# A change to a kernel

A Trainium2 kernel in Tile. Each change is traced through the code before it is run; then its result is given, and at the end why.

## The inputs

The reference program's inputs, by name, type and shape:

~~~text
x: float32 [4, 512, 128]
ctx_1024: float32 [4, 77, 128]
mask_1x1xSxS2_ik1: int32 [1, 1, 512, 77]
mask_BxS2_bf1: bool [4, 77]
L0_attn_W_charge: float32 [1, 128]
L0_attn_b_charge: float32 [1]
L0_attn_W_shell: float32 [64, 128]
L0_attn_b_shell: float32 [64]
L0_attn_omega: float32 [32, 64]
L0_attn_rff_bias: float32 [32]
L0_attn_W_combine: float32 [64, 320]
L0_attn_W_v: float32 [128, 128]
L0_attn_b_v: float32 [128]
L0_attn_W_out: float32 [128, 128]
L0_attn_b_out: float32 [128]
L0_attn_log_temp: float32 []
L0_xattn_w_q: float32 [128, 128]
L0_xattn_w_k: float32 [128, 128]
L0_xattn_w_v: float32 [128, 128]
L0_xattn_w_o: float32 [128, 128]
L0_ffn_W_r: float32 [128, 128]
L0_ffn_W_k: float32 [128, 128]
L0_ffn_W_v: float32 [128, 128]
L0_ffn_mu_r: float32 [128]
L0_ffn_mu_k: float32 [128]
L1_attn_w_qkv: float32 [384, 128]
L1_attn_w_proj: float32 [128, 128]
L1_attn_b_proj: float32 [128]
L1_xattn_W: float32 [128, 256]
L1_xattn_b: float32 [128]
L1_ffn_ln_g: float32 [128]
L1_ffn_ln_b: float32 [128]
L1_ffn_router_w: float32 [128, 8]
L1_ffn_up_W: float32 [8, 128, 512]
L1_ffn_up_b: float32 [8, 512]
L1_ffn_down_W: float32 [8, 512, 128]
L1_ffn_down_b: float32 [8, 128]
L1_ffn_spec0_W: float32 [2, 512, 512]
L1_ffn_spec0_b: float32 [2, 512]
L1_ffn_ln0_g: float32 [2, 512]
L1_ffn_ln0_b: float32 [2, 512]
L1_ffn_spec1a_W: float32 [2, 512, 256]
L1_ffn_spec1a_b: float32 [2, 256]
L1_ffn_spec1b_W: float32 [2, 256, 512]
L1_ffn_spec1b_b: float32 [2, 512]
L1_ffn_ln1_g: float32 [2, 512]
L1_ffn_ln1_b: float32 [2, 512]
L1_ffn_spec2_W: float32 [2, 512, 512]
L1_ffn_spec2_b: float32 [2, 512]
L2_attn_Wq: float32 [128, 128]
L2_attn_bq: float32 [128]
L2_attn_Wk: float32 [128, 128]
L2_attn_bk: float32 [128]
L2_attn_Wv: float32 [128, 128]
L2_attn_bv: float32 [128]
L2_attn_Wo: float32 [128, 128]
L2_attn_bo: float32 [128]
L2_xattn_g_x: float32 [128]
L2_xattn_b_x: float32 [128]
L2_xattn_g_l: float32 [128]
L2_xattn_b_l: float32 [128]
L2_xattn_w_q: float32 [128, 512]
L2_xattn_w_kv: float32 [128, 1024]
L2_xattn_w_out: float32 [512, 128]
L2_xattn_g_o: float32 [128]
L2_xattn_b_o: float32 [128]
L2_ffn_clip_x: float32 [1]
L2_ffn_clip_down: float32 [1]
L2_ffn_w_gate: float32 [352, 128]
L2_ffn_w_up: float32 [352, 128]
L2_ffn_w_down: float32 [128, 352]
L3_attn_w_qkv: float32 [384, 128]
L3_attn_w_proj: float32 [128, 128]
L3_xattn_Wq: float32 [128, 128]
L3_xattn_bq: float32 [128]
L3_xattn_Wk: float32 [128, 128]
L3_xattn_bk: float32 [128]
L3_xattn_Wv: float32 [128, 128]
L3_xattn_bv: float32 [128]
L3_xattn_Wo: float32 [128, 128]
L3_xattn_bo: float32 [128]
L3_ffn_router_w: float32 [8, 128]
L3_ffn_experts_bias: float32 [8]
L3_ffn_w1: float32 [8, 128, 256]
L3_ffn_w3: float32 [8, 128, 256]
L3_ffn_w2: float32 [8, 256, 128]
L3_ffn_sw1: float32 [1, 128, 256]
L3_ffn_sw3: float32 [1, 128, 256]
L3_ffn_sw2: float32 [1, 256, 128]
~~~

## The kernel

This version passes the check below. Parts that the changes do not touch are left out, as marked.

~~~python
import math
from contextlib import ExitStack, contextmanager
import numpy as np
import concourse.bass as bass
import concourse.tile as tile
from concourse import mybir
from concourse.masks import make_identity
F32 = mybir.dt.float32
F32R = mybir.dt.float32r
BF16 = mybir.dt.bfloat16
I32 = mybir.dt.int32
U8 = mybir.dt.uint8
# ... lines 13 to 15 left out
PSUM = bass.MemoryType.PSUM
DRAM = bass.MemoryType.DRAM
B, N, D, L = 4, 512, 128, 77
# ... lines 19 to 21 left out
CAP1 = (512, 256, 256, 1024, 512, 512, 256, 1536)
def T(a):
    return np.ascontiguousarray(np.asarray(a).T)
def layout(i):
    A = {}
# ... lines 27 to 36 left out
        A[name] = np.ascontiguousarray(np.concatenate([np.asarray(p) for p in parts], axis=1))
# ... lines 38 to 49 left out
    wo = np.asarray(i["L2_xattn_w_out"]).reshape(4, 128, D).transpose(1, 0, 2).reshape(128, 4 * D)
    pack("w_x2", [i["L2_xattn_w_q"], i["L2_xattn_w_kv"], wo])
# ... lines 52 to 57 left out
    for k, nm in (("s0", "spec0_W"), ("s1a", "spec1a_W"), ("s1b", "spec1b_W"), ("s2", "spec2_W"), ("dn", "down_W")):
        w = np.asarray(i["L1_ffn_" + nm])
        e, f, g = w.shape
# ... lines 61 to 69 left out
    def col(nm, v):
# ... lines 71 to 76 left out
        names[nm] = (sum(q.shape[1] for q in cols), k)
        cols.append(c.T)
# ... lines 79 to 104 left out
    def row(nm, v):
        v = np.asarray(v).reshape(1, -1)
        rn[nm] = (sum(q.shape[1] for q in rows), v.shape[1])
        rows.append(v)
# ... lines 109 to 127 left out
class K:
    def __init__(self, tc, A, names, rn, ctx):
        self.tc, self.nc, self.A, self.names, self.rn, self.ctx = tc, tc.nc, A, names, rn, ctx
        self.uid = 0
        p = lambda **k: ctx.enter_context(tc.tile_pool(**k))
        self.cp = p(name="const", bufs=1)
        self.sp = p(name="state", bufs=1)
        self.wk, self.mm, self.ne = None, self.mm1, 8
        self.dr = p(name="dr", bufs=1, space=DRAM)
    def nm(self, s="t"):
        self.uid += 1
        return f"{s}_{self.uid}"
# ... lines 140 to 147 stand in the diff
    def st(self, shape, tag, dt=F32, bufs=None):
        kw = {} if bufs is None else {"bufs": bufs}
        return self.sp.tile(list(shape), dt, tag=tag, name=self.nm(tag), **kw)
    def et(self):
        return self.w([128, N], "e", bufs=self.ne)
    def ring(self):
        r = (self.sm, self.sx, self.pa, self.sm, self.ot, self.sx, self.sm, self.mm1)
        self.rpos = getattr(self, "rpos", -1) + 1
        return r[self.rpos % 8]()
    def mm1(self):
        return self.ps.tile([128, 512], F32, tag="mm", name=self.nm("mm"), bufs=self.nb["mm"])
    def pa(self):
        return self.ps.tile([128, 512], F32, tag="pa", name=self.nm("pa"), bufs=self.nb["pa"])
    def sm(self):
        return self.ps.tile([128, 512], F32, tag="sm", name=self.nm("sm"), bufs=self.nb["sm"])
    def sx(self):
        return self.ps.tile([128, 512], F32, tag="sx", name=self.nm("sx"), bufs=self.nb["sx"])
    def ot(self):
        return self.ps.tile([128, 512], F32, tag="ot", name=self.nm("ot"), bufs=self.nb["ot"])
    def dram(self, shape, dt, tag, bufs=1):
        return self.dr.tile(list(shape), dt, tag=tag, name=self.nm(tag), bufs=bufs)
    def col(self, nm, p=128, j=0):
        o, k = self.names[nm]
        return self.cols[:p, o + j : o + j + 1]
    def row(self, nm):
        o, k = self.rn[nm]
        return self.rows[:, o : o + k]
    def rowb(self, nm, t):
        o, k = self.rn[nm]
        return self.rows[:, o : o + k].unsqueeze(1).to_broadcast([128, t, k])
    def setup(self):
        nc, A = self.nc, self.A
# ... lines 180 to 185 left out
        self.cols = self.c(A["cols"].shape)
        nc.sync.dma_start(self.cols, A["cols"])
        self.rows = self.c([128, A["rows"].shape[1]])
        nc.sync.dma_start(self.rows, A["rows"].to_broadcast([128, A["rows"].shape[1]]))
# ... lines 190 to 202 left out
    def load(self, nm, tag=None):
        t = self.t1(self.A[nm].shape)
        self.nc.scalar.dma_start(t, self.A[nm])
        return t
# ... lines 207 to 212 left out
    def norm_stats(self, y, n, w, p=128):
        nc = self.nc
        s6 = self.w([128, 4, 6], "s6", bufs=3)[:p, :n]
        mv = self.w([128, 4, 2], "mv", bufs=3)[:p, :n]
        for t in range(n):
            nc.vector.bn_stats(s6[:, t], y[:, t])
            nc.vector.bn_aggr(mv[:, t], s6[:, t])
# ... lines 220 to 242 left out
    def residual(self, b, p, bias=None, last=False):
# ... lines 244 to 250 left out
        nc.vector.tensor_tensor(y, p.rearrange("p (t d) -> p t d", d=D), x, ALU.add)
        yield
        yield from self.finish(b, y, last)
    def tok_out(self, lhsT, w):
        p = self.mm()
        for t in range(NT):
# ... lines 257 to 262 stand in the diff
            with self.tc.tile_pool(name="p_" + name, bufs=1, space=PSUM, reuse_waits="tile") as q:
# ... lines 264 to 323 stand in the diff
                self.mm = self.mm1
    def l0_attn_prep(self):
        nc, A = self.nc, self.A
        self.wa0 = self.load("w_a0")
        self.om4 = self.load("om4")
        self.wcm = self.t1([128, 3, 64])
# ... lines 330 to 352 left out
    def l0_attn(self):
# ... lines 354 to 356 left out
        def one(b):
# ... lines 358 to 421 left out
            for t in range(NT):
# ... lines 423 to 436 left out
                eT = self.w([128, N], "eT")
                nc.scalar.copy(eT[:, :n], p[:, :n])
                yield
                po = self.mm()
                for c in range(t + 1):
                    nc.tensor.matmul(po[:, :128], v[:, c], eT[:, c * 128 : (c + 1) * 128], start=(c == 0), stop=(c == t))
# ... lines 443 to 449 stand in the diff
        self.stk = [(self.t1([128, 8, N], BF16), self.t1([128, 8, nz, N], BF16)) for _ in range(nslot)]
        self.va = [self.t1([128, NT, 128 // dk, 32]) for _ in range(2)]
        one2 = float(np.array([0x3F803F80], np.uint32).view(np.float32)[0])
        for i, (q, k) in enumerate(self.stk):
            if nz == 1:
                nc.vector.memset(k[96:128].bitcast(F32), one2)
            else:
                nc.vector.memset(q[32:64].bitcast(F32), 0.0)
            for z in range(nz if nz == 2 else 0):
                nc.vector.memset(k[64 - 64 * z : 128 - 64 * z, :, z].bitcast(F32), 0.0)
                nc.vector.memset(k[64 * z + 32 : 64 * z + 64, :, z].bitcast(F32), one2)
            if i < 2:
                nc.gpsimd.memset(self.va[i], 0.0)
                nc.gpsimd.memset(self.va[i][:, :, :, dk : dk + 1], 1.0)
        self.nitem = 0
# ... lines 465 to 468 left out
    def stack(self, dst, f, dk, n, tag, rev):
        nc = self.nc
        H = 128 // dk
# ... lines 472 to 478 left out
        sc = self.dram([H, 3, dk, n], BF16, tag + "d", bufs=3)
# ... lines 480 to 490 left out
    def max_rows(self, m, q, dk, parts):
        nc = self.nc
        nz = 2 if dk == 8 else 1
        H = 8 * nz
        mT = self.sm()
        for t in range(NT):
            nc.tensor.transpose(mT[:H, t * 128 : (t + 1) * 128], m[:, t], self.ident)
        rest = mT[:H]
        for i in range(parts):
            c = self.w([16, N], f"mrow{i}", BF16)[:H]
# ... lines 501 to 504 left out
            if i + 1 < parts:
                r = self.w([16, N], f"mrest{i}", bufs=1)[:H]
                nc.vector.tensor_tensor(r, rest, c, ALU.subtract)
                rest = r
    def row_max(self, q, k, nk, parts, mask=None):
# ... lines 510 to 512 left out
        for t in range(NT):
            ts = slice(t * 128, (t + 1) * 128)
            for h0 in range(0, 8, hb):
                hs = min(hb, 8 - h0)
                ps = [self.sm() for _ in range(2)]
                for z in range(2):
                    if mask is not None:
                        nc.tensor.matmul(ps[z][:, : hs * nk], mask[0][:, ts], mask[1][:, : hs * nk], start=True, stop=False)
                for i in range(hs):
                    for z in range(2):
                        nc.tensor.matmul(
                            ps[z][:, i * nk : (i + 1) * nk],
                            q[: 64 * z + 48, h0 + i, ts],
# ... lines 526 to 536 left out
    def weigh(self, o, q, k, nk, parts, va, mask=None):
# ... lines 538 to 540 left out
        for g in range(0, 16, 4):
            ot = self.ot()
            for ci, (c, kn) in enumerate(kcs):
                es = []
                for h in range(g, g + 4):
                    s = self.sx()
# ... lines 547 to 551 left out
                    es.append(e)
# ... lines 553 to 564 left out
    def normalize(self, ot, o, g, dk):
# ... lines 566 to 568 left out
        p = self.transpose4(os.rearrange("p (t k) -> p t k", t=NT), self.pa).rearrange("p (t j k) -> p t j k", t=NT, j=4)
# ... lines 570 to 582 left out
    def values(self, va, lhsT, w, nk, dk, bias=None):
        nc = self.nc
        H = 128 // dk
        p = self.pa()
# ... lines 587 to 591 left out
        pv = p[:kn, : n * 128].rearrange("p (c h d) -> p c h d", c=n, h=H)
# ... lines 593 to 595 left out
        else:
            o_, k_ = self.rn[bias]
            for ci in range(n):
                nc.vector.tensor_tensor(dst[:, ci], pv[:, ci], self.rows[:kn, o_ : o_ + k_].rearrange("p (h d) -> p h d", h=H), ALU.add)
    def l0_xattn(self):
        nc, A = self.nc, self.A
        w = self.load("w_x0")
# ... lines 603 to 607 left out
        ones = self.t1([L, 128])
        nc.vector.memset(ones, 1.0)
        p = self.mm()
        nc.tensor.matmul(p, ones, mf, start=True, stop=True)
        some = self.t1([128, N])
# ... lines 613 to 618 left out
        nc.vector.tensor_scalar(some, some, RT8, None, op0=ALU.mult)
        idr = idr.rearrange("p i k -> p (i k)")
        st = {}
        def a(b):
            q, k, va = st[b] = self.take()
            p = self.pa()
# ... lines 625 to 629 left out
            p = self.pa()
# ... lines 631 to 636 left out
        def m(b):
            q, k, va = st[b]
            self.values(va, self.cT[:, b], w[:, 256:384], L, 8)
            yield from self.row_max(q, k, L, 2, (mb, idr))
        def c(b):
            q, k, va = st[b]
            st[b] = o = self.w([128, NT, 128], "on")
            yield from self.weigh(o, q, k, L, 2, va, mb)
        def d(b):
            p = self.tok_out(self.headsT(st[b]), w[:, 384:512])
            yield
            yield from self.residual(b, p)
        return (a, 3), (m, 9), (c, 8), (d, 4)
    def l0_ffn(self):
        nc = self.nc
        w = self.load("w_f0")
# ... lines 653 to 655 left out
        def c(b):
            xT = self.xT[b]
            xs = []
            for j, n in enumerate(("mur", "muk")):
# ... lines 660 to 662 left out
                xs.append(a)
# ... lines 664 to 679 left out
            yield from self.finish(b, y)
        return None, None, None, (c, 6)
    def l1_attn(self):
        nc = self.nc
        w = self.load("w_a1")
        st = {}
        def a(b):
            q, k, va = st[b] = self.take()
            for dst, o, sc, tag, rev in ((k, 128, 1.0, "k", True), (q, 0, RT8, "q", False)):
                p = self.pa()
# ... lines 690 to 695 left out
        def m(b):
            q, k, va = st[b]
            self.values(va, self.xT[b], w[:, 256:384], N, 8)
            yield from self.row_max(q, k, N, 2)
        def c(b):
            q, k, va = st[b]
            st[b] = o = self.w([128, NT, 128], "on")
            yield from self.weigh(o, q, k, N, 2, va)
        def d(b):
            p = self.tok_out(self.headsT(st[b]), w[:, 384:512])
            yield
            yield from self.residual(b, p, "bp1")
        return (a, 5), (m, 33), (c, 20), (d, 4)
    def l1_xattn(self):
        nc, A = self.nc, self.A
        w = self.load("w_x1")
        bx = self.t1([1, D])
        nc.scalar.dma_start(bx, A["b1x"])
        one = self.t1([1, 128])
        nc.vector.memset(one, 1.0)
# ... lines 716 to 724 left out
        def c(b):
            p = self.mm()
            for t in range(NT):
                ts = slice(t * 128, (t + 1) * 128)
                nc.tensor.matmul(p[:, ts], self.xT[b][:, ts], w[:, 0:128], start=True, stop=False)
                nc.tensor.matmul(p[:, ts], one, cb[:, b], start=False, stop=True)
            yield from self.residual(b, p)
        return None, None, None, (c, 4)
    def route_init(self):
        nc = self.nc
        self.rt = self.c(self.A["w_rt"].shape)
# ... lines 736 to 752 left out
        for c in range(v.shape[0]):
# ... lines 754 to 803 left out
    def after(self, i, j, sync=True):
# ... lines 805 to 809 left out
    def scatter(self, rows, ix, key, done):
        nc = self.nc
        for t in range(NT):
            for a in range(2):
# ... lines 814 to 822 left out
                done.append(i)
# ... lines 824 to 833 left out
    def l1_route(self):
        nc = self.nc
        self.w1, self.p1, self.sc1 = [None] * B, [None] * B, []
        def d(b):
# ... lines 838 to 853 left out
            self.p1[b] = self.places(b, sel)
            yield
            self.scatter(z, self.p1[b], "s1", self.sc1)
            yield
        return None, None, None, (d, 5)
    def weights1(self, e):
        nc, A = self.nc, self.A
        kd, a = e % 4, e // 4
        W = {"up": self.w([128, 512], "wup"), "dn": self.w([128, 4, D], "wdn"), "db": self.w([128, D], "wdb")}
        nc.sync.dma_start(W["up"], A["m_up"][e])
        if kd < 3:
            W["sp"] = self.w([128, 4, 512], "wsp")
            if kd == 1:
                W["sa"] = self.w([128, 4, 256], "wsa", bufs=1)
                nc.sync.dma_start(W["sa"], A["m_s1a"][a])
                nc.sync.dma_start(W["sp"][:, :2], A["m_s1b"][a])
            else:
                nc.sync.dma_start(W["sp"], A[f"m_s{kd}"][a])
        if kd < 2:
            W["sb"] = self.w([128, 512], "wsb")
            nc.sync.dma_start(W["sb"], A["s0b" if kd == 0 else "s1bb"][a : a + 1].to_broadcast([128, 512]))
        nc.sync.dma_start(W["dn"], A["m_dn"][e])
        nc.sync.dma_start(W["db"], A["dnb"][e : e + 1].to_broadcast([128, D]))
        return W
    def expert1(self, e, W, rows, n, done=()):
# ... lines 879 to 892 left out
        for f in range(4):
            p = self.mm()
            nc.tensor.matmul(p[:, :n], W["up"][:, f * 128 : (f + 1) * 128], xT, start=True, stop=True)
            t = self.w([128, N], f"h1_{f}")[:, :n]
            nc.scalar.activation(t, p[:, :n], AF.Gelu, bias=self.col("upb", 128, e * 4 + f))
            h.append(t)
            yield
        if kd in (1, 2):
            h2 = []
            for g in range(4 if kd == 2 else 2):
                p = self.mm()
                for f in range(4):
                    nc.tensor.matmul(p[:, :n], W["sp" if kd == 2 else "sa"][:, f, g * 128 : (g + 1) * 128], h[f], start=f == 0, stop=f == 3)
# ... lines 906 to 908 left out
                h2.append(t)
                yield
            h = h2
        if kd < 2:
            y = self.w([128, NT, 512], "y1")
            s6 = self.w([128, 4, 6], "s6", bufs=3)
            mv = self.w([128, 4, 2], "mv", bufs=3)
            for t in range(tn):
                p = self.mm()
                for f in range(len(h)):
                    nc.tensor.matmul(p, h[f][:, t * 128 : (t + 1) * 128], W["sp"][:, f], start=f == 0, stop=f == len(h) - 1)
                nc.vector.tensor_tensor(y[:, t], p, W["sb"], ALU.add)
                nc.vector.bn_stats(s6[:, t], y[:, t])
                nc.vector.bn_aggr(mv[:, t], s6[:, t])
# ... lines 923 to 928 left out
            for g in range(4):
# ... lines 930 to 936 left out
                h2.append(t)
# ... lines 938 to 940 left out
        for t in range(tn):
            for g in range(4):
                nc.tensor.matmul(p[:, t * 128 : (t + 1) * 128], h[g][:, t * 128 : (t + 1) * 128], W["dn"][:, g], start=g == 0, stop=g == 3)
        o = self.w([128, NT, D], "eo")[:, :tn]
        nc.vector.tensor_tensor(
            o, p[:, :n].rearrange("p (t d) -> p t d", t=tn), W["db"].unsqueeze(1).to_broadcast([128, tn, D]), ALU.add
        )
        nc.sync.dma_start(rows, o)
        yield
    def rows_of(self, e, o, n):
# ... lines 951 to 973 stand in the diff
            nc.vector.memset(lim[:, e : e + 1], float(CAP1[e]))
        ov = self.t1([1, 8])
        nc.vector.tensor_tensor(ov, cnt, lim, ALU.subtract)
        st = self.t1([1, 16], I32)
        nc.gpsimd.iota(st, pattern=[[128, 16]], base=0, channel_multiplier=0)
        sf = self.t1([1, 16])
# ... lines 980 to 986 left out
        nc.vector.tensor_reduce(mx, ov, AX.X, ALU.max)
        nc.vector.tensor_copy(oi[:, 8:9], mx)
        some = nc.values_load(oi[:, 8:9], min_val=0, max_val=16)
        with tc.If(some > 0):
            for e in range(8):
                We = self.weights1(e)
# ... lines 993 to 1000 stand in the diff
        w = self.w1[b]
        y = self.w([128, NT, D], "y")
        for t in range(NT):
            nc.vector.scalar_tensor_tensor(y[:, t], g[:, t, 0], w[:, t, 0:1], self.xk[b][:, t], op0=ALU.mult, op1=ALU.add)
            nc.vector.scalar_tensor_tensor(y[:, t], g[:, t, 1], w[:, t, 1:2], y[:, t], op0=ALU.mult, op1=ALU.add)
# ... lines 1006 to 1012 stand in the diff
        ebd = [self.t1([128, 4, NT, 128]) for _ in range(2)]
        for e in ebd:
            nc.gpsimd.memset(e, 0.0)
        bq = self.t1([128, 1])
# ... lines 1017 to 1022 stand in the diff
                nc.tensor.matmul(p, w[:, o : o + 128], self.xT[b], start=True, stop=True)
                f = self.w([128, N], "f")
                nc.scalar.activation(f, p, AF.Identity, bias=bias, scale=sc)
                yield
                self.stack(dst, f, dk, N, tag, rev)
                yield
        def m(b):
            q, k, va = st[b]
            self.values(va, self.xT[b], w[:, 256:384], N, dk, "bv2")
            m = self.w([128, NT, H], "nmax2")
            for h0 in range(0, H, 2):
                p = self.sm().rearrange("p (i t k) -> p i t k", i=2, t=NT)
# ... lines 1035 to 1045 left out
        def c(b):
            q, k, va = st[b]
            st[b] = o = self.w([128, NT, 128], "on")
            for g in (0, 4):
                e = ebd[g // 4]
                for j0 in (0, 2):
                    s = self.sx().rearrange("p (i t k) -> p i t k", i=2, t=NT)
# ... lines 1053 to 1077 left out
                            start=True,
                            stop=True,
                            tile_position=(0, 32 * j),
                        )
                self.normalize(ot, o, g, dk)
                yield
        def d(b):
# ... lines 1085 to 1101 stand in the diff
        r = self.rstd(mv[:, :, 1], B, p=L)
        for b in range(B):
            nc.vector.tensor_scalar(ck[:, b], ck[:, b], mv[:, b, 0:1], r[:, b : b + 1], op0=ALU.subtract, op1=ALU.mult)
# ... lines 1105 to 1111 stand in the diff
        )
        mk = self.t1([1, B * L], U8)
        nc.scalar.dma_start(mk, A["cmask"])
# ... lines 1115 to 1131 stand in the diff
            t = (self.t1([128, 2, N], F32R), self.t1([65, 2, N], F32R), self.t1([128, 2, NP], F32R), self.t1([65, 2, NP], F32R))
            sl.append(t)
            f1 = self.w([128, 2 * NP], "f1", bufs=1)
            nc.vector.memset(f1[64:65], 1.0)
            nc.vector.tensor_copy(t[3][64:65].rearrange("p h n -> p (h n)"), f1[64:65])
        kvs, vs, outs, sums = {}, {}, {}, {}
        def a(j):
            b, i = j // 4, j % 4
            if i == 0:
# ... lines 1141 to 1146 left out
                p = self.transpose4(z, self.pa)
                kv = self.w([128, NP], "kv", bufs=1)
                nc.scalar.activation(kv[:, :N], p, AF.Identity, bias=self.col("bl"), scale=self.col("gl"))
                nc.gpsimd.tensor_copy(kv[:, N:], cn[:, b])
                kvs[b] = kh, kl = self.w([128, NP], "kvh", F32R), self.w([128, NP], "kvl", F32R)
                self.split_r(kh, kl, kv, nc.vector)
# ... lines 1153 to 1155 left out
            three = ((wh, kh), (wl, kh), (wh, kl))
# ... lines 1157 to 1159 left out
            p = self.pa()
# ... lines 1161 to 1170 left out
            for c in (slice(0, N), slice(N, NP)):
                n = c.stop - c.start
                p = self.pa()
# ... lines 1174 to 1184 left out
            if i == 0:
                v = vs[b] = self.w([128, 5, 512], "v2")
                for c in range(5):
                    kn = 128 if c < 4 else L + 1
                    p = self.pa()
# ... lines 1190 to 1194 left out
        def m(j):
# ... lines 1196 to 1198 left out
            for hh in range(2):
                for t in range(NT):
                    ts = slice(t * 128, (t + 1) * 128)
                    p = self.sm()
                    nc.tensor.matmul(p, Q1[:, hh, ts], K1[:, hh, :N], start=True, stop=True)
                    nc.vector.tensor_reduce(m[:, 0, hh, t : t + 1], p, AX.X, ALU.max, negate=True)
                    yield
                p = self.sm()[:, : NT * (L + 1)].rearrange("p (t k) -> p t k", t=NT)
                for t in range(NT):
                    ts = slice(t * 128, (t + 1) * 128)
                    nc.tensor.matmul(p[:, t], Q1[:, hh, ts], K1[:, hh, N:], start=True, stop=False)
                    nc.tensor.matmul(p[:, t], one, mrow[:, b], start=False, stop=True)
# ... lines 1211 to 1213 left out
            mT = self.sm()
# ... lines 1215 to 1219 left out
        def c(j):
# ... lines 1221 to 1225 left out
            def scores(c):
# ... lines 1227 to 1229 left out
                for hh in range(2):
                    s = self.sx()
# ... lines 1232 to 1236 left out
                    else:
                        nc.scalar.activation(e[:kn], s[:kn], AF.Exp, bias=mcol[:, b : b + 1])
                    ee.append(e)
# ... lines 1240 to 1265 left out
            outs[j] = oT
            sums[j] = es
            yield
        def d(j):
            b, i = j // 4, j % 4
            es, oT = sums[j], outs[j]
            p = self.mm()
            for hh in range(2):
                for t in range(NT):
                    nc.tensor.matmul(p[:, hh * NT + t : hh * NT + t + 1], es[:, hh, t * 128 : (t + 1) * 128], ones[:, 0:1], start=True, stop=True)
# ... lines 1276 to 1280 left out
            p = self.transpose4(rx.rearrange("p t j d -> p t (j d)"))
            nc.vector.tensor_tensor(oT, p, oT, ALU.mult)
            yield
            if i < 3:
                return
            p = self.mm()
# ... lines 1287 to 1293 stand in the diff
            xb = self.w([128, NT, D], "xb")
            nc.gpsimd.tensor_tensor(xb, self.xk[b], self.rowb("bo", NT), ALU.add)
            yield
            y = self.w([128, NT, D], "y")
            for t in range(NT):
                nc.vector.tensor_scalar(y[:, t], pv[:, t], mv[:, t, 0:1], r[:, t : t + 1], op0=ALU.subtract, op1=ALU.mult)
# ... lines 1300 to 1302 left out
            yield from self.finish(b, y)
        return (a, 12), (m, 22), (c, 11), (d, 8), 4 * B
    def max_all(self, m, n):
# ... lines 1306 to 1310 left out
        one = self.w([1, 128], "mxone")
        nc.vector.memset(one, 1.0)
        p = self.mm()
        nc.tensor.matmul(p[:, 0:1], one, r, start=True, stop=True)
# ... lines 1315 to 1322 left out
    def quant_w(self, w, n):
        nc = self.nc
        k = w.shape[1]
# ... lines 1326 to 1329 left out
        q = self.w([128, 352], "wq", BF16)[:n, :k]
# ... lines 1331 to 1345 left out
    def l2_ffn(self):
        nc, A = self.nc, self.A
# ... lines 1348 to 1351 left out
        pb = lambda: self.ps.tile([128, 1024], BF16, tag="mm", name=self.nm("mmb"), bufs=1)[:, :512]
        for nm in ("w_fg", "w_fu"):
            wT[nm] = self.t1([128, 352], BF16)
            p = pb()
            for j, (o, n) in enumerate(parts):
                wl = self.w([128, 352], "wl")
                nc.sync.dma_start(wl[:n, :128], A[nm][o : o + n])
                q, wsc[nm, j] = self.quant_w(wl[:n, :128], n)
                nc.tensor.transpose(p[:, o : o + n], q, self.identb[:n, :n])
            nc.scalar.copy(wT[nm], p[:, :352])
        wl = self.w([128, 352], "wl")
        nc.sync.dma_start(wl, A["w_fd"])
        q, dsc = self.quant_w(wl, 128)
# ... lines 1365 to 1385 left out
        hh = [self.t1([128, 3, N]) for _ in range(B)]
# ... lines 1387 to 1404 left out
        merge([(up(b), 1) for b in range(B)])
# ... lines 1406 to 1408 left out
        def down(b):
# ... lines 1410 to 1415 left out
            for t in range(NT):
                ts = slice(t * 128, (t + 1) * 128)
                for j, (o, n) in enumerate(parts):
                    nc.tensor.matmul(p[:, ts], hq[:n, j, ts], wdT[:n, j], start=j == 0, stop=j == 2)
# ... lines 1420 to 1423 left out
            yield from self.finish(b, y)
        merge([(down(b), 1 + 0.001 * b) for b in range(B)])
    def l3_attn(self):
        nc, tc = self.nc, self.tc
        w = self.load("w_a3")
        H, dk = 16, 8
        ones = self.t1([128, 128])
        nc.vector.memset(ones, 1.0)
        ext = self.t1([128, 2, H])
        nc.vector.memset(ext[:, 0], -1e30)
        nc.vector.memset(ext[:, 1], 1e30)
        self.q3, self.k3 = (self.dram([B, H, dk, N], F32, t) for t in ("gq", "gk"))
# ... lines 1436 to 1438 left out
        def a(b):
            q, k, va = st[b] = self.take()
            for dst, dd, o, sc, tag, rev in ((k, self.k3, 128, 1.0, "k", True), (q, self.q3, 0, RT8, "q", False)):
                p = self.pa()
# ... lines 1443 to 1449 left out
        def m(b):
# ... lines 1451 to 1453 left out
            nc.gpsimd.tensor_copy(vt.rearrange("p t (h d) -> p t h d", h=H), va[:, :, :, :dk])
            nc.sync.dma_start(self.v3[b], vt)
            p = self.pa()
            for c in range(NT):
                nc.tensor.matmul(p[:, :128], ones, vt[:, c], start=c == 0, stop=c == NT - 1)
# ... lines 1459 to 1462 left out
            for t in range(NT):
                n = (t + 1) * 128
                ts = slice(t * 128, n)
                hb = N // n
                for h0 in range(0, 8, hb):
                    hs = min(hb, 8 - h0)
                    ps = [self.sm()[:, : hs * n].rearrange("p (h n) -> p h n", h=hs) for _ in range(2)]
                    for i in range(hs):
                        for z in range(2):
                            nc.tensor.matmul(
                                ps[z][:, i], q[: 64 * z + 48, h0 + i, ts], k[: 64 * z + 48, h0 + i, z, :n], start=True, stop=False
# ... lines 1474 to 1484 left out
        def c(b):
# ... lines 1486 to 1488 left out
            for g in range(0, H, 4):
                ot = self.ot()
                for c in range(NT):
                    c0 = c * 128
                    es = []
                    for h in range(g, g + 4):
                        s = self.sx()
# ... lines 1496 to 1499 left out
                        es.append(e)
# ... lines 1501 to 1512 left out
                p = self.transpose4(os.rearrange("p (t k) -> p t k", t=NT), self.pa).rearrange("p (t j k) -> p t j k", t=NT, j=4)
# ... lines 1514 to 1531 left out
        run_items([((a, 4), (m, 30), (c, 20), None)])
# ... lines 1533 to 1538 left out
        nc.tensor.matmul(p[:1, 0:1], e2[:, 0:1], ones[:, 0:1], start=True, stop=True)
# ... lines 1540 to 1544 left out
        def d(b):
            p = self.tok_out(self.headsT(self.o3[b]), w[:, 384:512])
            yield
            yield from self.residual(b, p)
        return d, 4
    def clipped_attn(self):
        nc, tc = self.nc, self.tc
        H, dk = 16, 8
        for b in range(B):
            od = self.dram([H, 128, NT, dk], F32, "go")
            v = self.et().rearrange("p (t d) -> p t d", t=NT)
            nc.sync.dma_start(v, self.v3[b])
            vd = self.dram([H, 128, NT, dk], F32, "gvh")
            for t in range(NT):
                nc.sync.dma_start(vd[:, :, t].rearrange("h p d -> p h d"), v[:, t].rearrange("p (h d) -> p h d", h=H))
            with tc.For_i(0, H, 1) as i:
                q, k = self.et()[:dk], self.et()[:dk]
                v, o = self.w([128, NT, dk], "cv", bufs=1), self.w([128, NT, dk], "co", bufs=1)
                one = lambda d: d[bass.ds(i, 1)].rearrange("o a ... -> (o a) ...")
                nc.sync.dma_start(q, one(self.q3[b]))
                nc.sync.dma_start(k, one(self.k3[b]))
                nc.sync.dma_start(v, one(vd))
# ... lines 1567 to 1588 left out
                nc.sync.dma_start(one(od), o)
            for t in range(NT):
                nc.sync.dma_start(self.o3[b][:, t].rearrange("p (h d) -> p h d", h=H), od[:, :, t].rearrange("h p d -> p h d"))
    def l3_xattn(self, pre=None):
        nc = self.nc
        w = self.load("w_x3")
        bq = self.t1([128, 1])
        nc.vector.tensor_scalar(bq, self.col("bq3"), RT8, None, op0=ALU.mult)
        st = {}
        def a(b):
            q, k, va = st[b] = self.take()
            p = self.pa()
            nc.tensor.matmul(p[:, :L], w[:, 128:256], self.cT[:, b], start=True, stop=True)
            f = self.w([128, N], "f")
            nc.scalar.activation(f[:, :L], p[:, :L], AF.Identity, bias=self.col("bk3"))
            self.stack(k, f[:, :L], 8, L, "k77", True)
            yield
            if pre:
                yield from pre[0](b)
            p = self.pa()
            nc.tensor.matmul(p, w[:, 0:128], self.xT[b], start=True, stop=True)
            f = self.w([128, N], "f")
            nc.scalar.activation(f, p, AF.Identity, bias=bq, scale=RT8)
            yield
            self.stack(q, f, 8, N, "q", False)
            yield
        def m(b):
            q, k, va = st[b]
            self.values(va, self.cT[:, b], w[:, 256:384], L, 8, "bv3")
            yield from self.row_max(q, k, L, 2)
        def c(b):
            q, k, va = st[b]
            st[b] = o = self.w([128, NT, 128], "on")
            yield from self.weigh(o, q, k, L, 2, va)
        def d(b):
            p = self.tok_out(self.headsT(st[b]), w[:, 384:512])
            yield
            yield from self.residual(b, p, "bo3")
        return (a, 7 if pre else 3), (m, 9), (c, 8), (d, 4)
    def l3_route(self):
        nc = self.nc
        self.w3, self.p3, self.sc3 = [None] * B, [None] * B, []
        sw = self.load("e_sw")
        def d(b):
            p = self.mm()
            for t in range(NT):
                nc.tensor.matmul(p[:, t * 8 : t * 8 + 8], self.xT[b][:, t * 128 : (t + 1) * 128], self.rt[:, 8:], start=True, stop=True)
            sel, self.w3[b] = self.top2(p[:, : NT * 8].rearrange("p (t e) -> p t e", t=NT), "eb")
            yield
            self.p3[b] = self.places(b, sel)
            yield
            self.scatter(self.xk[b], self.p3[b], "s3", self.sc3)
            yield
            p = yield from self.expert3(sw, self.xT[b], N)
            y = self.xk[b]
            nc.vector.tensor_tensor(y, p.rearrange("p (t d) -> p t d", t=NT), y, ALU.add)
            yield
        return None, None, None, (d, 8)
    def expert3(self, w, xT, n, bufs=2):
        nc = self.nc
        h = []
        for f in range(2):
# ... lines 1651 to 1660 left out
            h.append(t)
# ... lines 1662 to 1669 left out
    def l3_experts(self):
        nc, tc = self.nc, self.tc
        BK = 256
        NB = 2 * B * N // BK + 7
# ... lines 1674 to 1686 left out
        ji = self.t1([1, NB], I32)
        nc.gpsimd.iota(ji, pattern=[[1, NB]], base=0, channel_multiplier=0)
        jf = self.t1([1, NB])
        nc.vector.tensor_copy(jf, ji)
        ge = self.t1([1, NB, 8])
        nc.vector.tensor_tensor(ge, jf.unsqueeze(2).to_broadcast([1, NB, 8]), st.unsqueeze(1).to_broadcast([1, NB, 8]), ALU.is_ge)
        ex = self.t1([1, NB])
# ... lines 1694 to 1696 left out
        g2 = self.t1([1, NB, 7])
        nc.vector.tensor_tensor(g2, ge[:, :, :7], step[:, :7].unsqueeze(1).to_broadcast([1, NB, 7]), ALU.mult)
        ro = self.t1([1, NB])
        nc.vector.tensor_reduce(ro, g2, AX.X, ALU.add)
        nc.vector.scalar_tensor_tensor(ro, jf, float(BK), ro, op0=ALU.mult, op1=ALU.add)
        tab = self.t1([1, 2, NB], I32)
# ... lines 1703 to 1706 left out
        def one(j):
            e = nc.values_load(tab[:, 0, j : j + 1], engines=SP, min_val=0, max_val=7)
            r = nc.values_load(tab[:, 1, j : j + 1], engines=SP, min_val=0, max_val=8 * B * N + 6 * BK)
            w = self.w([128, 768], "w3e", bufs=4)
            nc.sync.dma_start(w, self.A["e_w"][bass.ds(e, 1)].rearrange("o p c -> (o p) c"))
            x = self.w([128, 2, D], "x3", bufs=4)
            rows = self.xr[bass.ds(r, BK)].rearrange("(p t) d -> p t d", p=128)
            i = nc.sync.dma_start(x, rows)
            for k in self.sc3:
                self.after(i, k)
            self.free(i, "b3")
            yield
            p = self.mm()
            for t in range(2):
                nc.tensor.transpose(p[:, t * 128 : (t + 1) * 128], x[:, t], self.ident)
            xT = self.w([128, BK], "x3T", bufs=4)
            nc.scalar.copy(xT, p[:, :BK])
            yield
            p = yield from self.expert3(w, xT, BK, 4)
            o = self.w([128, 2, D], "o3", bufs=4)
            nc.vector.tensor_copy(o, p[:, :BK].rearrange("p (t d) -> p t d", t=2))
            i = nc.sync.dma_start(rows, o)
# ... lines 1729 to 1744 stand in the diff
            for t in range(NT):
                for a in range(2):
                    nc.vector.scalar_tensor_tensor(y[:, t], g[:, t, a], w[:, t, a : a + 1], y[:, t], op0=ALU.mult, op1=ALU.add)
            for _ in self.finish(b, y, True):
                pass
LAYERS = ["l0_attn", "l0_xattn", "l0_ffn", "l1_attn", "l1_xattn", "l1_ffn", "l2_attn", "l2_xattn", "l2_ffn", "l3_attn", "l3_xattn", "l3_ffn"]
def merge(gs):
    gs = [[g, n, 0] for g, n in gs]
    while gs:
        e = min(gs, key=lambda e: (e[2] + 1) / e[1])
        e[2] += 1
        try:
# ... lines 1757 to 1762 stand in the diff
def run_items(layers, ahead=True):
    items = []
    for fs in layers:
        for b in range(fs[4] if len(fs) > 4 else B):
            if fs[0] is None and len(items) >= B:
                items[b - B][3].append((fs[3], b))
            else:
                items.append([[(f, b)] if f else [] for f in fs[:4]])
    n = len(items)
    for k in range(-2, n + 1):
        gs = []
        for s in range(4):
            if 0 <= k + 2 - s < n and items[k + 2 - s][s]:
                fs = items[k + 2 - s][s]
                gs.append((chain(*[f[0](b) for f, b in fs]), sum(f[1] for f, _ in fs)))
                if s == 0 and ahead:
                    merge(gs)
                    gs = []
        merge(gs)
def build(tc, A, names, rn, layers=LAYERS):
    with ExitStack() as ctx:
        k = K(tc, A, names, rn, ctx)
        k.setup()
        k.run(layers)
        if layers[-1] != LAYERS[-1]:
            for b in range(B):
                tc.nc.sync.dma_start(A["out"].rearrange("(b t p) d -> b p t d", b=B, p=128)[b], k.xk[b])
def kernel(**inputs):
    import concourse.bacc as bacc
    from concourse.bass_utils import run_bass_kernel_spmd
    arrays, names, rn = layout(inputs)
    nc = bacc.Bacc("TRN2", target_bir_lowering=False, num_devices=1)
    A = {n: nc.dram_tensor("in_" + n, a.shape, mybir.dt.from_np(a.dtype), kind="ExternalInput").ap() for n, a in arrays.items()}
# ... lines 1796 to 1798 left out
    r = run_bass_kernel_spmd(nc, [{"in_" + n: a for n, a in arrays.items()}], core_ids=[0])
    return np.asarray(r.results[0]["out"]).reshape(B, N, D)
~~~

## The check

Each version is built for the chip and then run in the instruction-level simulator with its race detector on. The run must end, and the outputs must be finite and agree with the reference within bounds. A version can fail by a data race, a semaphore race, a deadlock, NaN or inf, wrong values, a read of memory that it has not written, or a refusal by the build. The simulator fills memory that was never written with NaN and refuses most reads of bytes that still belong to an earlier tile. Tile gives a tile its slot at its first write; tiles of one tag take their slots in the order in which the code first writes them, while other ready work may be reordered; a deadlock over slots is found when the kernel is built. The race detector takes semaphore waits and drains, with what follows from them, as order. Queue order serves between TensorE's matmuls and transposes, except in the row-tile case below; on another engine it does not order a compute instruction's write after an earlier compute instruction's read, whatever the distance. It also counts as data races, when nothing orders them, two engines on one PSUM bank and 32-partition quadrant, reads included; two matmuls from different row tiles of one tiling mode into one bank and quadrant; and two Pool instructions in which different Q7 cores both read or both write the same 16 partitions, the cores being counted from each operand's start partition. A wait on an engine's compute instruction covers its earlier compute instructions. Most reads of SBUF or PSUM bytes last written under another tensor's name are refused, padding included.

## Change 1, to the kernel above

~~~diff
--- before.py
+++ after.py
@@ -140,8 +140,8 @@
     def c(self, shape, dt=F32, tag=None):
         tag = tag or self.nm("c")
         return self.cp.tile(list(shape), dt, tag=tag, name=self.nm(tag))
-    def t1(self, shape, dt=F32):
-        return self.wk.tile(list(shape), dt, tag=self.nm("t1"), name=self.nm("t1"), bufs=1)
+    def t1(self, shape, dt=F32, pool=None):
+        return (pool or self.wk).tile(list(shape), dt, tag=self.nm("t1"), name=self.nm("t1"), bufs=1)
     def w(self, shape, tag, dt=F32, bufs=None):
         kw = {} if bufs is None else {"bufs": bufs}
         return self.wk.tile(list(shape), dt, tag=tag, name=self.nm(tag), **kw)
@@ -257,6 +257,11 @@
             self.nc.tensor.matmul(p[:, t * 128 : (t + 1) * 128], lhsT[:, t * 128 : (t + 1) * 128], w, start=True, stop=True)
         return p
     @contextmanager
+    def outer(self, name):
+        with self.tc.tile_pool(name="o_" + name, bufs=1, reuse_waits="tile") as p:
+            self.wk = p
+            yield p
+    @contextmanager
     def phase(self, name, bufs=2, pa=1, sm=3, sx=2, ot=1, mm=1):
         self.nb = dict(pa=pa, sm=sm, sx=sx, ot=ot, mm=mm)
         with self.tc.tile_pool(name="w_" + name, bufs=bufs, reuse_waits="tile") as p:
@@ -264,60 +269,65 @@
                 self.wk, self.ps = p, q
                 yield
     def run(self, layers):
-        ls = [n for n in layers if n in ("l0_attn",)]
-        if ls:
-            with self.phase("p0", B):
-                self.mm = self.ring
-                self.l0_attn()
-                self.mm = self.mm1
-        ls = [n for n in layers if n in ("l0_xattn", "l0_ffn", "l1_attn", "l1_xattn")]
-        if "l1_ffn" in layers or "l3_ffn" in layers:
+        has = lambda *n: any(k in layers for k in n)
+        if has("l1_ffn", "l3_ffn"):
             self.route_init()
-        if "l1_ffn" in layers:
-            ls.append("l1_route")
-        if ls:
-            with self.phase("p1"):
-                if "l0_xattn" in ls or "l1_attn" in ls:
-                    self.stacks(3, 8)
-                run_items([getattr(self, n)() for n in ls])
-        if "l1_ffn" in layers:
+        with self.outer("s1"):
+            if has("l0_xattn", "l1_attn"):
+                self.stacks(3, 8)
+            if has("l0_attn"):
+                with self.phase("p0"):
+                    self.mm = self.ring
+                    self.l0_attn()
+                    self.mm = self.mm1
+            ls = [n for n in layers if n in ("l0_xattn", "l0_ffn", "l1_attn", "l1_xattn")]
+            if has("l1_ffn"):
+                ls.append("l1_route")
+            if ls:
+                with self.phase("p1"):
+                    run_items([getattr(self, n)() for n in ls])
+        if has("l1_ffn"):
             with self.phase("p2"):
                 self.mm = self.ring
                 self.l1_experts()
                 self.mm = self.mm1
-        if "l1_ffn" in layers or "l2_attn" in layers:
-            with self.phase("p3"):
-                if "l2_attn" in layers:
-                    self.stacks(3, 16)
-                if "l1_ffn" in layers:
-                    merge([(chain(*[self.l1_combine(b) for b in range(B)]), 1)])
-                if "l2_attn" in layers:
-                    run_items([self.l2_attn()])
-        if "l2_xattn" in layers:
-            with self.phase("p4", pa=2, sm=2, sx=2):
-                run_items([self.l2_xattn()], False)
-        if "l2_ffn" in layers:
-            with self.phase("p5"):
-                self.mm = self.ring
-                self.l2_ffn()
-                self.mm = self.mm1
-        ls = [n for n in layers if n in ("l3_attn", "l3_xattn", "l3_ffn")]
-        if ls:
-            with self.phase("p6"):
-                self.ne = 6
-                if ls != ["l3_ffn"]:
-                    self.stacks(3, 8)
-                pre = self.l3_attn() if "l3_attn" in ls else None
-                items = []
-                if "l3_xattn" in ls:
-                    items.append(self.l3_xattn(pre))
-                elif pre:
-                    items.append((None, None, None, pre))
-                if "l3_ffn" in ls:
-                    items.append(self.l3_route())
-                if items:
-                    run_items(items)
-        if "l3_ffn" in ls:
+        with self.outer("x2") as x2:
+            if has("l2_xattn"):
+                with self.phase("p3a"):
+                    self.l2_xattn_prep(x2)
+            if has("l1_ffn", "l2_attn"):
+                with self.phase("p3"):
+                    pre = self.l1_combine if has("l1_ffn") else None
+                    if has("l2_attn"):
+                        self.stacks(3, 16)
+                        run_items([self.l2_attn(pre)])
+                    else:
+                        run_items([(None, None, None, (pre, 1))])
+            if has("l2_xattn"):
+                with self.phase("p4", pa=2, sm=2, sx=2):
+                    run_items([self.l2_xattn()], False)
+        with self.outer("s6"):
+            if has("l3_attn", "l3_xattn"):
+                self.stacks(3, 8)
+            if has("l2_ffn"):
+                with self.phase("p5"):
+                    self.mm = self.ring
+                    self.l2_ffn()
+                    self.mm = self.mm1
+            if has("l3_attn", "l3_xattn", "l3_ffn"):
+                with self.phase("p6"):
+                    self.ne = 6
+                    pre = self.l3_attn() if has("l3_attn") else None
+                    items = []
+                    if has("l3_xattn"):
+                        items.append(self.l3_xattn(pre))
+                    elif pre:
+                        items.append((None, None, None, pre))
+                    if has("l3_ffn"):
+                        items.append(self.l3_route())
+                    if items:
+                        run_items(items)
+        if has("l3_ffn"):
             with self.phase("p7"):
                 self.mm = self.ring
                 self.l3_experts()
@@ -443,7 +453,7 @@
                 nc.scalar.copy(oT[:, t * 128 : n], po[:, :128])
                 yield
             yield from self.residual(b, self.tok_out(oT, wa[:, 320:448]), "bo0")
-        merge([(one(b), 1) for b in range(B)])
+        window([lambda b=b: one(b) for b in range(B)], 2)
     def stacks(self, nslot, dk):
         nc = self.nc
         nz = 2 if dk == 8 else 1
@@ -951,23 +961,6 @@
         return self.xr[e * B * N + o : e * B * N + o + n].rearrange("(p t) d -> p t d", p=128)
     def l1_experts(self):
         nc, tc = self.nc, self.tc
-        gens = []
-        W = {}
-        def one(e, o, n):
-            if o == 0:
-                W[e] = self.weights1(e)
-            yield
-            yield from self.expert1(e, W[e], self.rows_of(e, o, n), n, self.sc1)
-        blocks = [(e, o, min(512, CAP1[e] - o)) for e in (3, 0, 1, 2, 7, 4, 5, 6) for o in range(0, CAP1[e], 512)]
-        live = []
-        while blocks or live:
-            while blocks and len(live) < 2:
-                live.append(one(*blocks.pop(0)))
-            for g in list(live):
-                try:
-                    next(g)
-                except StopIteration:
-                    live.remove(g)
         cnt = self.run8[:1, B]
         lim = self.t1([1, 8])
         for e in range(8):
@@ -993,8 +986,16 @@
                 n = nc.values_load(oi[:, e : e + 1], min_val=0, max_val=(B * N - CAP1[e]) // 128)
                 with tc.For_i(0, n, 1) as i:
                     r = self.xr[bass.ds(e * B * N + CAP1[e] + i * 128, 128)].rearrange("(p t) d -> p t d", p=128)
-                    for _ in self.expert1(e, We, r, 128):
+                    for _ in self.expert1(e, We, r, 128, self.sc1):
                         pass
+        W = {}
+        def one(e, o, n):
+            if o == 0:
+                W[e] = self.weights1(e)
+            yield
+            yield from self.expert1(e, W[e], self.rows_of(e, o, n), n, self.sc1)
+        blocks = [(e, o, min(512, CAP1[e] - o)) for e in (3, 0, 1, 2, 7, 4, 5, 6) for o in range(0, CAP1[e], 512)]
+        window([lambda k=k: one(*k) for k in blocks], 2)
     def l1_combine(self, b):
         nc = self.nc
         g = self.gather(self.p1[b])
@@ -1006,7 +1007,7 @@
         nc.gpsimd.tensor_tensor(y, y, self.xk[b], ALU.add)
         yield
         yield from self.finish(b, y)
-    def l2_attn(self):
+    def l2_attn(self, pre=None):
         nc = self.nc
         w = self.load("w_a2")
         H, dk, R = 8, 16, 96
@@ -1017,6 +1018,8 @@
         nc.vector.tensor_scalar(bq, self.col("bq2"), 0.25, None, op0=ALU.mult)
         st = {}
         def a(b):
+            if pre:
+                yield from pre(b)
             q, k, va = st[b] = self.take()
             for dst, o, sc, bias, tag, rev in ((k, 128, 1.0, self.col("bk2"), "k", True), (q, 0, 0.25, bq, "q", False)):
                 p = self.pa()
@@ -1085,17 +1088,19 @@
             p = self.tok_out(self.headsT(st[b]), w[:, 384:512])
             yield
             yield from self.residual(b, p, "bo2")
-        return (a, 4), (m, 5), (c, 6), (d, 4)
+        return (a, 8), (m, 5), (c, 6), (d, 4)
     def split_r(self, hi, lo, src, eng=None):
         self.nc.scalar.copy(hi, src)
         (eng or self.nc.gpsimd).tensor_tensor(lo, src, hi.bitcast(F32), ALU.subtract)
-    def l2_xattn(self):
+    def l2_xattn_prep(self, pool):
         nc, A = self.nc, self.A
-        w = self.load("w_x2")
-        H, NK, NP = 8, N + L, N + L + 1
-        wh, wl = self.t1([128, 3, 512], F32R), self.t1([128, 3, 512], F32R)
+        wq = self.t1([128, 1536])
+        nc.scalar.dma_start(wq, A["w_x2"][:, :1536])
+        wo = self.t1([128, 4, D], F32, pool)
+        nc.scalar.dma_start(wo, A["w_x2"][:, 1536:].rearrange("p (n d) -> p n d", n=4))
+        wh, wl = self.t1([128, 3, 512], F32R, pool), self.t1([128, 3, 512], F32R, pool)
         for i in range(3):
-            self.split_r(wh[:, i], wl[:, i], w[:, i * 512 : (i + 1) * 512])
+            self.split_r(wh[:, i], wl[:, i], wq[:, i * 512 : (i + 1) * 512])
         ck = self.t1([L, B, D])
         nc.scalar.dma_start(ck, A["ck"])
         mv = self.norm_stats(ck, B, D, L)
@@ -1105,7 +1110,7 @@
         p = self.mm()
         for b in range(B):
             nc.tensor.transpose(p[:, b * L : (b + 1) * L], ck[:, b], self.ident[:L, :L])
-        cn = self.t1([128, B, L + 1])
+        cn = self.t1([128, B, L + 1], F32, pool)
         nc.vector.memset(cn[:, :, L:], 0.0)
         nc.vector.tensor_scalar(
             cn[:, :, :L], p[:, : B * L].rearrange("p (b l) -> p b l", b=B), self.col("gx"), self.col("bx"), op0=ALU.mult, op1=ALU.add
@@ -1115,17 +1120,22 @@
         mf = self.t1([1, B, L + 1])
         nc.vector.memset(mf, 0.0)
         nc.vector.tensor_copy(mf[:, :, :L], mk.rearrange("p (b l) -> p b l", b=B))
-        mrow = self.t1([1, B, L + 1], BF16)
+        mrow = self.t1([1, B, L + 1], BF16, pool)
         nc.vector.tensor_scalar(mrow, mf, 0.0, -1e30, op0=ALU.is_equal, op1=ALU.mult)
         mkT = self.t1([L, B], U8)
         nc.scalar.dma_start(mkT, A["cmaskT"])
-        mcol = self.t1([L, B])
+        mcol = self.t1([L, B], F32, pool)
         nc.vector.tensor_copy(mcol, mkT)
         nc.vector.tensor_scalar(mcol, mcol, 0.0, -1e30, op0=ALU.is_equal, op1=ALU.mult)
-        one = self.t1([1, 128], BF16)
+        one = self.t1([1, 128], BF16, pool)
         nc.vector.memset(one, 1.0)
-        ones = self.t1([128, 64])
+        ones = self.t1([128, 64], F32, pool)
         nc.vector.memset(ones, 1.0)
+        self.x2 = (wh, wl, wo, cn, mrow, mcol, one, ones)
+    def l2_xattn(self):
+        nc, A = self.nc, self.A
+        H, NP = 8, N + L + 1
+        wh, wl, wo, cn, mrow, mcol, one, ones = self.x2
         NS = 3
         sl = []
         for _ in range(NS):
@@ -1287,7 +1297,7 @@
             for t in range(NT):
                 ts = slice(t * 128, (t + 1) * 128)
                 for n in range(4):
-                    nc.tensor.matmul(p[:, ts], outs[4 * b + n][:, ts], w[:, 1536 + n * 128 : 1664 + n * 128], start=n == 0, stop=n == 3)
+                    nc.tensor.matmul(p[:, ts], outs[4 * b + n][:, ts], wo[:, n], start=n == 0, stop=n == 3)
             pv = p.rearrange("p (t d) -> p t d", t=NT)
             mv = self.norm_stats(pv, NT, D)
             r = self.rstd(mv[:, :, 1], NT)
@@ -1729,16 +1739,7 @@
             self.free(i, "b3")
             self.st3.append(i)
             yield
-        live, n = [], 0
-        while n < NB or live:
-            while n < NB and len(live) < 3:
-                live.append(one(n))
-                n += 1
-            for g in list(live):
-                try:
-                    next(g)
-                except StopIteration:
-                    live.remove(g)
+        window([lambda j=j: one(j) for j in range(NB)], 3)
         for b in range(B):
             g = self.gather(self.p3[b], self.st3)
             w, y = self.w3[b], self.xk[b]
@@ -1757,6 +1758,16 @@
             next(e[0])
         except StopIteration:
             gs.remove(e)
+def window(fs, n):
+    fs, live = list(fs), []
+    while fs or live:
+        while fs and len(live) < n:
+            live.append(fs.pop(0)())
+        for g in list(live):
+            try:
+                next(g)
+            except StopIteration:
+                live.remove(g)
 def chain(*gs):
     for g in gs:
         yield from g
~~~

### Trace

1. Hunks in order.
   - `t1` gains `pool`.
   - `outer` opens an SBUF pool and sets `self.wk`.
   - `run` is rewritten. `stacks(3, 8)` moves into pools `s1` and `s6`; `p0` drops from 4 to 2 buffers; a new phase `p3a` builds the l2_xattn constants into `x2`; `l1_combine` becomes `pre` of `l2_attn`.
   - `l0_attn` uses `window(..., 2)`.
   - `l1_experts` puts the `tc.If` overflow part before the ordinary blocks, and overflow loads get `self.sc1`.
   - `l2_attn.a` runs `pre(b)` first, with weight 8.
   - `l2_xattn` splits: `wq` and `wo` replace `w`, and `self.x2` carries eight tiles.
   - The out-projection operand becomes `wo[:, n]`. `l3_experts` uses `window(..., 3)`. `window` is added.

2. Does each allocation find an open pool? `outer` sets `self.wk = p` before `stacks`, so `self.t1` in `stacks` goes to `s1` or `s6`. Each `phase` then sets `self.wk, self.ps = p, q`. After a phase ends `self.wk` is a closed pool, but the next user is always another `phase` or `outer`. `route_init` now runs with `wk` None. Earlier it ran after `p0` had closed, where a `wk` tile would have come from a closed pool; its printed line uses `self.c`, and the rest is left out. In `p3a` the helpers `norm_stats` and `rstd` get `wk` of `p3a`, and `self.mm` is `mm1` because the line after `l1_experts` restores it.

3. Do the stack tiles outlive their readers? `s1` covers `p0` and `p1`; the takers are `l0_xattn` and `l1_attn`, both in `p1`. `stacks(3, 16)` in `p3` replaces `self.stk` and sets `self.nitem = 0`, and `s6` replaces them again before `l3_attn` and `l3_xattn`. No taker runs between `s6`'s `stacks` and `p6`, as `l2_ffn` shows no `take`. The zero and one rows are written once by the memsets, as when the memsets stood at the start of `p1`. The lifetimes hold.

4. Space. One `stacks(3, 8)` is 3 × (8192 + 16384) + 2 × 8192 = 90112 bytes a partition.
   - `p0` gains that but halves its default-buffer tags.
   - `p5` gains it too; its visible large part is `hh`, 4 × 6144 = 24576.
   - `p6` is unchanged in sum.
   - `p3` gains `x2`: 2048 + 12288 + 1248 + 624 + 16 + 256 + 256 = 16736. With `stacks(3, 16)` at 3 × 16384 + 8192 = 57344 and `ebd` at 16384, that is 90464, about the stacks of `p1` alone.
   - `p4` loses `w` (8192, of which `wo` keeps 2048 in `x2`), `ck` and the mask staging.
   
   The Trainium skill's SBUF page gives about 208 KiB usable on trn2. The full totals cannot be formed from the printed lines; nothing visible comes near.

5. `window` at `l0_attn`. First pass: generators 0 and 1 go live, each is advanced once. They have the same yield count, so both end in one pass, and 2 and 3 start next. Each holds one `oT`, and one `eT` per `t`. With two slots per tag, `oT` of b=2 is first written after the `tok_out` of b=0 in code order, so its release does not depend on a later tile. Earlier four lockstep generators had four slots: the same ratio. Could one generator need three slots of one tag at once? In the printed lines each `eT` is last read by the matmuls of its own `t`. Lines 358 to 421 are left out. PSUM: the ring's eight calls give sm 3, sx 2, pa, ot, mm, matching eight banks, now with fewer users.

6. `window` elsewhere. For `l1_experts` the block list starts (3,0), (3,512), (0,0) and two are live, exactly the removed loop. `W[e]` is set in the o=0 block before the o=512 block reads it, since the live list keeps order. The lambdas bind `k=k`, `j=j` and `b=b`. For `l3_experts`, three live, popped in order, unchanged.

7. The `If` before the blocks. It reads `cnt = self.run8[:1, B]`, written by the routing in `p1`, not by the experts. Rows at `e * B * N + CAP1[e] + i * 128` lie above the ordinary rows of expert e, so the two parts share no row and the order between them changes no value. Overflow loads formerly passed `done=()`, and the earlier blocks had waited on `self.sc1`. Now `expert1(e, We, r, 128, self.sc1)` carries the scatters itself, which restores what the move took away. The body of `after` is left out.

8. What else leaned on the `If` coming last? `l1_combine` calls `self.gather(self.p1[b])` with no list, while `l3` passes `self.st3`. Could the ordinary stores then race with the gather? In `l3` the store is followed by `self.free(i, "b3")` and `self.st3.append(i)`, so an explicit list goes with a call to `free`. In `expert1` the store is plainly `nc.sync.dma_start(rows, o)` with no `free` after it, so a tracked DRAM tensor would order gather after store. If `gather` itself drops edges on `xr`, the DRAM bytes would be unordered; the Trainium skill's DMA page says that two DMAs on one engine are not ordered without the completion semaphore. The bodies of `gather` and `free` are left out, so this stays a risk and not a finding.

9. `pre` in `l2_attn.a`. `run_items` merges stage a alone first, since `s == 0 and ahead`. At k=-2, a(0) runs `l1_combine(0)` wholly, `finish` included, then the projections read `self.xT[0]`. At k=0, a(2) does b=2 before m(1) and c(0); at k=1, a(3) precedes d(0), and the two touch different b. At the end no a remains. The `y` tiles of `l1_combine` are consumed within a, before a later `y` is written in d. Without `l2_attn`, `(None, None, None, (pre, 1))` makes four items since the list is still empty.

10. Operands of the l2_xattn split. Packed `w_x2` is 512 + 1024 + 512 = 2048 columns. `wq` takes columns 0 to 1535, and `split_r` reads slices 0:512, 512:1024 and 1024:1536. `wo` takes 1536 to 2047 as (4, 128), so `wo[:, 3]` equals the old 1920:2048. The tuple order `wh, wl, wo, cn, mrow, mcol, one, ones` matches on both sides. Each is written in `p3a` and read in `p4`, with `x2` open throughout. `wq`, `ck`, `mf`, `mk` and `mkT` stay in `p3a` and have no printed reader in `l2_xattn`. `NK` is gone and appears in no printed line there. `wo` is F32 like the old slice, in SBUF, which TensorE may read.

11. Weighing. No printed line shows a certain fault. The riskiest new access is the l1 gather after ordinary expert stores that no later `If` follows. It is closed, as far as can be seen, by `nc.sync.dma_start(rows, o)` carrying no `free`, which leaves its tracked dependency. Next come the slots of `p0` in the unseen part of `l0_attn`, and the space of `p5`. The forecast is a pass, with a DRAM data race the leading alternative.

Verdict before the run: it passes the check (chance of passing: 64 in 100).

### Result

The version passed the check.

## Why change 1 passed

A near version deadlocked:

~~~text
DeadlockException: Deadlock detected!
Tile xb_250_780 (needed by I-781, InstTensorTensor from kernel.py::248) is waiting for a slot of tag 'xb' of pool 'w_p0' (bufs=2); all of that tag's slots are held by xb_244_762, xb_247_771.
Tile run8_4773_17187 (needed by I-17188, InstMemset from kernel.py::799) is waiting for a slot of tag 'run8' of pool 'state' (bufs=1); all of that tag's slots are held by run8_1264_4104.
Tile v0_104_336 (needed by I-337, InstTensorTensor from kernel.py::397) is waiting for a slot of tag 'v0' of pool 'w_p0' (bufs=2); all of that tag's slots are held by v0_100_322, v0_102_329.
[cut]
~~~

From that version to this one:

~~~diff
--- before.py
+++ after.py
@@ -454,5 +454,5 @@
                 yield
             yield from self.residual(b, self.tok_out(oT, wa[:, 320:448]), "bo0")
-        merge([(one(b), 1) for b in range(B)])
+        window([lambda b=b: one(b) for b in range(B)], 2)
     def stacks(self, nslot, dk):
         nc = self.nc
@@ -996,13 +996,5 @@
             yield from self.expert1(e, W[e], self.rows_of(e, o, n), n, self.sc1)
         blocks = [(e, o, min(512, CAP1[e] - o)) for e in (3, 0, 1, 2, 7, 4, 5, 6) for o in range(0, CAP1[e], 512)]
-        live = []
-        while blocks or live:
-            while blocks and len(live) < 2:
-                live.append(one(*blocks.pop(0)))
-            for g in list(live):
-                try:
-                    next(g)
-                except StopIteration:
-                    live.remove(g)
+        window([lambda k=k: one(*k) for k in blocks], 2)
     def l1_combine(self, b):
         nc = self.nc
@@ -1748,14 +1740,5 @@
             self.st3.append(i)
             yield
-        live, n = [], 0
-        while n < NB or live:
-            while n < NB and len(live) < 3:
-                live.append(one(n))
-                n += 1
-            for g in list(live):
-                try:
-                    next(g)
-                except StopIteration:
-                    live.remove(g)
+        window([lambda j=j: one(j) for j in range(NB)], 3)
         for b in range(B):
             g = self.gather(self.p3[b], self.st3)
@@ -1776,4 +1759,14 @@
         except StopIteration:
             gs.remove(e)
+def window(fs, n):
+    fs, live = list(fs), []
+    while fs or live:
+        while fs and len(live) < n:
+            live.append(fs.pop(0)())
+        for g in list(live):
+            try:
+                next(g)
+            except StopIteration:
+                live.remove(g)
 def chain(*gs):
     for g in gs:
~~~

The place most easily broken is phase `p0`. `self.phase("p0", B)` became `self.phase("p0")`, whose default is `bufs=2`, so each default tag there has two slots, not four. `window([lambda b=b: one(b) for b in range(B)], 2)` keeps it right: only two `one(b)` generators are live, and the admission test `while fs and len(live) < n` starts the third only once one has ended. Two live generators then share two slots.

The near version has the same two slots (its message says `bufs=2` of `w_p0`) but keeps `merge([(one(b), 1) for b in range(B)])`. Equal weights make `merge` take the four generators in turn. The third one's `v0_104_336` waits while `v0_100_322` and `v0_102_329` hold both slots; `xb_250_780` waits behind `xb_244_762` and `xb_247_771`. Likely the cycle is this: the holders are released only by later work of the first two generators, whose new tiles come after the third's in code order. The lines that allocate and write `v0` are not printed. The waiting `run8` tile is likely a consequence.

The rule is Tile's: slots are given at first write, in code order within a tag, and a slot deadlock is found at build. The passing kernel before the change was protected by four slots for four generators.

The trace in hindsight. Step 5 decided it: two live generators against two slots. The recount agrees: 90112, 57344, 16736 and 90464 bytes, and the ring's three `sm`, two `sx` and one each of `pa`, `ot`, `mm`.

Step 11 put the weight elsewhere: it named the l1 gather the riskiest access and the slots of `p0` only next, though the near version fails there. Steps 5, 7 and 8 rested on left-out lines: part of `l0_attn`, and the bodies of `after`, `gather` and `free`. Step 4 formed no full total.

The pass settles, for the check, that space suffices, that the slots of `p0` do not deadlock, and that the race named in step 8 is not reported in the passing version. It settles nothing about the chip.

To carry over. When a change lowers a pool's `bufs` under interleaved generators that hold tiles across yields, count the generators live at once against the slots of each tag, and check that the limit on live generators went down with it.
